# Deeper gathered-row buffering in the routed-expert phase: three extra row slots and a new gather issue order

A Trainium2 kernel in raw Bass, reviewed for correctness before it was run.

## The reference

~~~python
import numpy as np
import jax
import jax.numpy as jnp
def _softmax(x, axis=-1):
    return jax.nn.softmax(x, axis=axis)
def _gelu(x):
    return jax.nn.gelu(x, approximate=True)
def _silu(x):
    return jax.nn.silu(x)
def _sigmoid(x):
    return jax.nn.sigmoid(x)
def _layernorm(x, axis=-1, eps=1e-05):
    m = jnp.mean(x, axis=axis, keepdims=True)
    v = jnp.var(x, axis=axis, keepdims=True)
    return (x - m) / jnp.sqrt(v + eps)
def _scatter_add(tgt, idx, src, axis=0):
    return tgt.at[idx].add(src)
def _segment_sum(src, seg, n):
    return jax.ops.segment_sum(src, seg, n)
kernel_name = 'mk_decoder_preln_d1_seqx_r4_457c2c'
def setup_inputs(seed: int=0):
    np.random.seed(seed)
    _w = jnp.asarray
    def _rec_inputs():
        import jax
        import jax.numpy as jnp
        _rk = jax.random.key(seed)
        x = -0.000125 + 0.9999 * jax.random.normal(jax.random.fold_in(_rk, 1), (4, 512, 512), jnp.float32)
        _lenS = 512 - jax.random.randint(jax.random.fold_in(_rk, 7), (4,), 0, max(1, 512 // 4) + 1, jnp.int32)
        _lenS2 = 512 - jax.random.randint(jax.random.fold_in(_rk, 8), (4,), 0, max(1, 512 // 4) + 1, jnp.int32)
        itok_BxS_13_99985 = jax.random.randint(jax.random.fold_in(_rk, 11), (4, 512), 13, 99986, jnp.int32)
        _ctx_2048P = jax.random.normal(jax.random.fold_in(_rk, 12), (4, 16, 512), jnp.float32)
        _ctx_2048c = jax.random.dirichlet(jax.random.fold_in(_rk, 512), 0.3 * jnp.ones((16,), jnp.float32), (4, 512))
        _ctx_2048t = jnp.einsum('bsk,bkd->bsd', _ctx_2048c, _ctx_2048P)
        _ctx_2048t = _ctx_2048t * jax.lax.rsqrt(jnp.mean(jnp.square(_ctx_2048t)) + 1e-12) * 0.953939
        ctx_2048 = 6.82029e-06 + 0.0200006 * (_ctx_2048t + 0.3 * jax.random.normal(jax.random.fold_in(_rk, 612), (4, 512, 512), jnp.float32))
        return (x, itok_BxS_13_99985, ctx_2048)
    x, itok_BxS_13_99985, ctx_2048 = _rec_inputs()
    def _L0_attn_setup():
        import jax, jax.numpy as jnp
        import numpy as np
        B, N, DIM = (2, 512, 512)
        H, DH = (16, 128)
        SOFTCAP = 50.0
        SCALE = DH ** (-0.5)
        key = jax.random.key(seed)
        k1, k2, k3, k4 = jax.random.split(key, 4)
        s = 1.0 / np.sqrt(DIM)
        x = jax.random.normal(k1, (B, N, DIM), dtype=jnp.float32)
        w_qkv = jax.random.normal(k2, (DIM, 3 * H * DH), dtype=jnp.float32) * s
        w_gates = jax.random.normal(k3, (DIM, H), dtype=jnp.float32) * s
        w_out = jax.random.normal(k4, (H * DH, DIM), dtype=jnp.float32) * s
        return {'x': x, 'w_qkv': w_qkv, 'w_gates': w_gates, 'w_out': w_out}
    _L0_attn_all = _L0_attn_setup()
    _L0_attn_in = {k: v for k, v in _L0_attn_all.items() if k in ('w_qkv', 'w_gates', 'w_out')}
    del _L0_attn_all
    def _L0_xattn_setup():
        import jax, jax.numpy as jnp
        import numpy as np
        B, S, D = (4, 1024, 512)
        E = 4
        F = 2048 // E
        VOCAB = 25000
        key = jax.random.key(seed)
        k1, k2, k3, k4, k5 = jax.random.split(key, 5)
        hidden_states = jax.random.normal(k1, (B, S, D), dtype=jnp.float32)
        token_ids = jax.random.randint(k2, (B, S), 0, VOCAB, dtype=jnp.int64)
        Wg = jax.random.normal(k3, (E, F, D), dtype=jnp.float32) * 0.02
        Wu = jax.random.normal(k4, (E, F, D), dtype=jnp.float32) * 0.02
        Wd = jax.random.normal(k5, (E, D, F), dtype=jnp.float32) * 0.02
        return {'hidden_states': hidden_states, 'token_ids': token_ids, 'Wg': Wg, 'Wu': Wu, 'Wd': Wd}
    _L0_xattn_all = _L0_xattn_setup()
    _L0_xattn_in = {k: v for k, v in _L0_xattn_all.items() if k in ()}
    del _L0_xattn_all
    def _L0_ffn_setup():
        import jax, jax.numpy as jnp
        import numpy as np
        H = 512
        I = 352
        E = 8
        TOP_K = 2
        N_SHARED = 2
        I_SH = I * N_SHARED
        NORM_TOPK = True
        def _moe_forward(hidden_states, gate_w, expert_gate, expert_up, expert_down, shared_gate, shared_up, shared_down):
            bsz, seq_len, hdim = hidden_states.shape
            x = hidden_states.reshape(-1, hdim)
            logits = x @ gate_w.T
            probs = jax.nn.softmax(logits, axis=-1)
            routing_weights, selected = jax.lax.top_k(probs, TOP_K)
            if NORM_TOPK:
                routing_weights = routing_weights / (routing_weights.sum(axis=-1, keepdims=True) + 1e-20)
            combine = jnp.sum(jax.nn.one_hot(selected, E, dtype=routing_weights.dtype) * routing_weights[..., None], axis=1)
            g_sh = x @ shared_gate.T
            u_sh = x @ shared_up.T
            out = jax.nn.silu(g_sh) * u_sh @ shared_down.T
            g = jnp.einsum('nh,eih->nei', x, expert_gate)
            u = jnp.einsum('nh,eih->nei', x, expert_up)
            y = jnp.einsum('nei,ehi->neh', jax.nn.silu(g) * u, expert_down)
            out = out + jnp.einsum('neh,ne->nh', y, combine)
            return out.reshape(bsz, seq_len, hdim)
        key = jax.random.key(seed)
        ks = jax.random.split(key, 8)
        s = 0.02
        return {'hidden_states': jax.random.normal(ks[0], (1, 256, H), dtype=jnp.float32), 'gate_w': jax.random.normal(ks[1], (E, H), dtype=jnp.float32) * s, 'expert_gate': jax.random.normal(ks[2], (E, I, H), dtype=jnp.float32) * s, 'expert_up': jax.random.normal(ks[3], (E, I, H), dtype=jnp.float32) * s, 'expert_down': jax.random.normal(ks[4], (E, H, I), dtype=jnp.float32) * s, 'shared_gate': jax.random.normal(ks[5], (I_SH, H), dtype=jnp.float32) * s, 'shared_up': jax.random.normal(ks[6], (I_SH, H), dtype=jnp.float32) * s, 'shared_down': jax.random.normal(ks[7], (H, I_SH), dtype=jnp.float32) * s}
    _L0_ffn_all = _L0_ffn_setup()
    _L0_ffn_in = {k: v for k, v in _L0_ffn_all.items() if k in ('gate_w', 'expert_gate', 'expert_up', 'expert_down', 'shared_gate', 'shared_up', 'shared_down')}
    del _L0_ffn_all
    return {'x': x, 'itok_BxS_13_99985': itok_BxS_13_99985, 'ctx_2048': ctx_2048, 'L0_attn_w_qkv': _L0_attn_in['w_qkv'], 'L0_attn_w_gates': _L0_attn_in['w_gates'], 'L0_attn_w_out': _L0_attn_in['w_out'], 'L0_ffn_gate_w': _L0_ffn_in['gate_w'], 'L0_ffn_expert_gate': _L0_ffn_in['expert_gate'], 'L0_ffn_expert_up': _L0_ffn_in['expert_up'], 'L0_ffn_expert_down': _L0_ffn_in['expert_down'], 'L0_ffn_shared_gate': _L0_ffn_in['shared_gate'], 'L0_ffn_shared_up': _L0_ffn_in['shared_up'], 'L0_ffn_shared_down': _L0_ffn_in['shared_down']}
def reference(x, itok_BxS_13_99985, ctx_2048, L0_attn_w_qkv, L0_attn_w_gates, L0_attn_w_out, L0_ffn_gate_w, L0_ffn_expert_gate, L0_ffn_expert_up, L0_ffn_expert_down, L0_ffn_shared_gate, L0_ffn_shared_up, L0_ffn_shared_down):
    import jax
    import jax.numpy as jnp
    def _L0_attn_ref(x, w_qkv, w_gates, w_out):
        import jax, jax.numpy as jnp
        import numpy as np
        B, N, DIM = (2, 512, 512)
        H, DH = (16, 128)
        SOFTCAP = 50.0
        SCALE = DH ** (-0.5)
        b, n, _ = x.shape
        qkv = (x @ w_qkv).reshape(b, n, 3, H, DH).transpose(2, 0, 3, 1, 4)
        q, k, v = (qkv[0], qkv[1], qkv[2])
        q = q * SCALE
        sim = jnp.einsum('bhid,bhjd->bhij', q, k)
        sim = jnp.tanh(sim / SOFTCAP) * SOFTCAP
        mask_value = -jnp.finfo(sim.dtype).max
        causal_mask = jnp.triu(jnp.ones((n, n), dtype=bool), 1)
        sim = jnp.where(causal_mask, mask_value, sim)
        attn = jax.nn.softmax(sim, axis=-1)
        out = jnp.einsum('bhij,bhjd->bhid', attn, v)
        gates = jax.nn.sigmoid(x @ w_gates)
        out = out * gates.transpose(0, 2, 1)[..., None]
        out = out.transpose(0, 2, 1, 3).reshape(b, n, H * DH) @ w_out
        return out
    def _L0_xattn_ref(hidden_states, token_ids, Wg, Wu, Wd):
        import jax, jax.numpy as jnp
        import numpy as np
        B, S, D = (4, 1024, 512)
        E = 4
        F = 2048 // E
        VOCAB = 25000
        tokens_per_expert = VOCAB // E
        tid = jnp.clip(token_ids, 0, VOCAB - 1)
        expert_ids = jnp.minimum(tid // tokens_per_expert, E - 1)
        out = jnp.zeros_like(hidden_states)
        for e in range(E):
            g = jax.nn.silu(jnp.einsum('bsd,fd->bsf', hidden_states, Wg[e]))
            u = jnp.einsum('bsd,fd->bsf', hidden_states, Wu[e])
            y = jnp.einsum('bsf,df->bsd', g * u, Wd[e])
            out = jnp.where((expert_ids == e)[..., None], y, out)
        return out
    def _L0_ffn_ref(hidden_states, gate_w, expert_gate, expert_up, expert_down, shared_gate, shared_up, shared_down):
        import jax, jax.numpy as jnp
        import numpy as np
        H = 512
        I = 352
        E = 8
        TOP_K = 2
        N_SHARED = 2
        I_SH = I * N_SHARED
        NORM_TOPK = True
        def _moe_forward(hidden_states, gate_w, expert_gate, expert_up, expert_down, shared_gate, shared_up, shared_down):
            bsz, seq_len, hdim = hidden_states.shape
            x = hidden_states.reshape(-1, hdim)
            logits = x @ gate_w.T
            probs = jax.nn.softmax(logits, axis=-1)
            routing_weights, selected = jax.lax.top_k(probs, TOP_K)
            if NORM_TOPK:
                routing_weights = routing_weights / (routing_weights.sum(axis=-1, keepdims=True) + 1e-20)
            combine = jnp.sum(jax.nn.one_hot(selected, E, dtype=routing_weights.dtype) * routing_weights[..., None], axis=1)
            g_sh = x @ shared_gate.T
            u_sh = x @ shared_up.T
            out = jax.nn.silu(g_sh) * u_sh @ shared_down.T
            g = jnp.einsum('nh,eih->nei', x, expert_gate)
            u = jnp.einsum('nh,eih->nei', x, expert_up)
            y = jnp.einsum('nei,ehi->neh', jax.nn.silu(g) * u, expert_down)
            out = out + jnp.einsum('neh,ne->nh', y, combine)
            return out.reshape(bsz, seq_len, hdim)
        return _moe_forward(hidden_states, gate_w, expert_gate, expert_up, expert_down, shared_gate, shared_up, shared_down)
    x = x + _L0_attn_ref(_layernorm(x, axis=-1), L0_attn_w_qkv, L0_attn_w_gates, L0_attn_w_out)
    x = x + _L0_xattn_ref(_layernorm(x, axis=-1), itok_BxS_13_99985, ctx_2048, ctx_2048, ctx_2048)
    x = x + _L0_ffn_ref(_layernorm(x, axis=-1), L0_ffn_gate_w, L0_ffn_expert_gate, L0_ffn_expert_up, L0_ffn_expert_down, L0_ffn_shared_gate, L0_ffn_shared_up, L0_ffn_shared_down)
    return x
_drawn_inputs = setup_inputs
def setup_inputs(seed=0):
    import zlib
    import numpy as np
    out = dict(_drawn_inputs(seed))
    spreads = {}
    factors = {}
    for name, (base, spread) in spreads.items():
        noise = np.random.default_rng([zlib.crc32(name.encode()), seed]).standard_normal(out[name].shape)
        drawn = base * np.exp(spread * noise) if base else spread * noise
        out[name] = jnp.asarray(drawn.astype(out[name].dtype))
    for name, factor in factors.items():
        out[name] = (out[name] * factor).astype(out[name].dtype)
    return out
~~~

## The kernel before

This version passed the check below.

Parts that the change does not touch are left out, as marked.

~~~python
from contextlib import ExitStack
import concourse.bass as bass
from concourse import mybir
F32 = mybir.dt.float32
F32R = mybir.dt.float32r
ALU = mybir.AluOpType
ACT = mybir.ActivationFunctionType
P = 128
BATCH, SEQ, D = 4, 512, 512
T = BATCH * SEQ
KC = D // P
TILES = T // P
TB = SEQ // P
HEADS, DH = 16, 128
SOFTCAP = 50.0
SCALE = DH ** -0.5
EPS = 1e-5
PCOLS = sum(SEQ - P * j for j in range(TB))
BLOCK = 32
POFF = {0: 0, 1: SEQ, 3: 2 * SEQ - P, 2: 2 * SEQ}
VOCAB, TOKEN_EXPERTS = 25000, 4
IDS_PER_EXPERT = VOCAB // TOKEN_EXPERTS
PT = TILES // 2
XTILES = TILES + TOKEN_EXPERTS - 1
XBEFORE = (TILES - TB) - (TOKEN_EXPERTS - 1)
XEARLY = TILES - TB + TOKEN_EXPERTS
CLASSES = 3 * TOKEN_EXPERTS
FULL_STEPS = 3
EARLY_FROM, LATE_FROM = 6, 12
LATE = 3
EXPERTS, TOPK, INNER = 8, 2, 352
SHARED = 2 * INNER
ETILES = TOPK * T // P + EXPERTS - 1
ETABLE = ETILES + ETILES % 2
IC = -(-INNER // P)
SC = -(-SHARED // P)
GROUPS = HEADS // TB
U = HEADS * BATCH
CT_COLS = TOKEN_EXPERTS * KC * D
SH_COLS, SH_REST = D, SHARED - D
SH_WIDTH = 2 * D + -(-(2 * SH_REST + EXPERTS) // 64) * 64
SH_UP_COLS, SH_DOWN_COLS = KC * SH_WIDTH, SC * D
UP, DOWN = KC * 2 * INNER, IC * D
EXP_AT = CT_COLS + SH_UP_COLS + SH_DOWN_COLS
PRE_JOBS, PRE_JOB = 34, 1536
PRE_COLS = PRE_JOBS * PRE_JOB
assert PRE_COLS >= EXP_AT + EXPERTS * (UP + DOWN)
def build(nc, x, token_ids, wqk_in, wv_in, wgates, wo_in, pre, out):
    with ExitStack() as ctx:
        I32, U32 = mybir.dt.int32, mybir.dt.uint32
        SBUF0, ALIGN = 16512, 64
        OPERANDS, OPERAND_ALIGN = 192, 256
# ... lines 53 to 64 left out
        def sem(name):
            return ctx.enter_context(nc.semaphore(name))
        bank = [ctx.enter_context(nc.psum_tensor(f"bank{i}", [P, 512], F32)) for i in range(8)]
        sb = Region(SBUF0)
        resid = sb("resid", [P, TILES, D])
        ident = sb("ident", [P, P])
        earlier = sb("earlier", [P, P])
        ones = sb("ones", [P, P])
# ... lines 73 to 83 left out
        rows_at = sb.at
        rows = sb("rows", [P, TB, D])
        xT_odd = Region(rows_at)("xT_odd", [P, 2, KC, P], F32R)
        first_region = sb.at
# ... lines 88 to 93 left out
        x3_late = sb("x3_late", [P, PT, D])
        routing_at = sb.at
        weights_at = first_region + 4 * TILES * D
        sb = Region(weights_at)
        expert_w = sb("expert_w", [P, 2, 2 * (UP + DOWN)], F32R)
        second_region = weights_at + 4 * 2 * (UP + DOWN)
        sb = Region(second_region)
        sh_up_hi = sb("sh_up_hi", [P, KC, SH_WIDTH], F32R)
        sh_up_lo = sb("sh_up_lo", [P, KC, SH_WIDTH], F32R)
        sh_down_hi = sb("sh_down_hi", [P, SC, D], F32R)
        sh_down_lo = sb("sh_down_lo", [P, SC, D], F32R)
        raw_at = sb.at
        x3_early = sb("x3_early", [P, PT, D])
        xT_hi = sb("xT_hi", [P, KC, P], F32R)
        xT_lo = sb("xT_lo", [P, KC, P], F32R)
        act_sb = sb("act_sb", [P, SHARED])
        aT_hi = sb("aT_hi", [P, SC, P], F32R)
        aT_lo = sb("aT_lo", [P, SC, P], F32R)
        assert sb.at <= nc.sbuf_usable_end
        early_acts = Region(raw_at)("early_acts", [P, LATE_FROM - 1 - EARLY_FROM, SHARED])
        mid_acts = Region(weights_at)("mid_acts", [P, EARLY_FROM - FULL_STEPS, SHARED])
        sb = Region(second_region + 4 * 2 * (UP + DOWN))
        aT_hi_late = sb("aT_hi_late", [P, SC, P], F32R)
        aT_lo_late = sb("aT_lo_late", [P, SC, P], F32R)
        assert sb.at <= second_region + 4 * 2 * KC * SH_WIDTH
        sb = Region(first_region)
        late_acts = sb("late_acts", [P, LATE, SHARED])
        aT_hi_odd = sb("aT_hi_odd", [P, SC, P], F32R)
        aT_lo_odd = sb("aT_lo_odd", [P, SC, P], F32R)
        assert sb.at <= routing_at
        sb = Region(second_region)
        place_hot = sb("place_hot", [P, TOPK * TILES, P], F32R)
        tile_hot = sb("tile_hot", [P, TOPK * TILES, ETABLE])
        tile_vals = sb("tile_vals", [P, TOPK * TILES, 3 * ETABLE], F32R)
        NE = EXPERTS * TILES
        class Routing:
            def __init__(self, name, at):
                self.region = sb = Region(at)
                self.chosen, self.running, self.ahead, self.places, self.above, self.restart = (
                    sb(f"{name}_{n}", [P, NE]) for n in ("chosen", "running", "ahead", "places", "above", "restart"))
                self.tile_of = sb(f"{name}_tile_of", [P, ETILES, EXPERTS - 1])
                self.tile_f = sb(f"{name}_tile_f", [P, ETILES])
                self.slot_f = sb(f"{name}_slot_f", [P, TILES])
                self.full, self.upto, self.base = (sb(f"{name}_{n}", [P, EXPERTS]) for n in ("full", "upto", "base"))
        by_router = Routing("by_router", routing_at)
        sb = by_router.region
        logits = sb("logits", [P, NE])
        choice = [sb(f"choice{c}", [P, NE]) for c in range(TOPK)]
        best = sb("best", [P, TILES, 8])
        best_at = sb("best_at", [P, TILES, 8], U32)
        best_f = sb("best_f", [P, TILES, TOPK])
        odd_f = sb("odd_f", [P, ETILES])
        share = sb("share", [P, TOPK, TILES])
        share_hi = sb("share_hi", [P, TOPK, TILES], F32R)
# ... lines 148 to 150 left out
        slot_at = sb("slot_at", [P, 2, TOPK * TILES])
        ids_f = sb("ids_f", [P, 2, ETILES])
        weights_e = sb("weights_e", [P, ETILES])
        row_max = sb("row_max", [P, TILES])
        row_sum = sb("row_sum", [P, TILES])
        ids_e = sb("ids_e", [P, ETILES], U32)
        expert_e = sb("expert_e", [P, ETILES], I32)
        loads_e = sb("loads_e", [P, ETILES], I32)
        place_e = sb("place_e", [P, ETILES], I32)
        expert_end = sb("expert_end", [P, EXPERTS], I32)
        assert sb.at <= weights_at
        def x3(t):
            return x3_early[:, t, :] if t < PT else x3_late[:, t - PT, :]
        sb = Region(second_region)
        xn = rows
        causal = sb("causal", [P, 2, P])
        gate_den = sb("gate_den", [P, TILES, HEADS])
# ... lines 168 to 203 left out
        wqk_parts = nc.dram_tensor("wqk_parts", (HEADS, 2, P, 2 * KC * DH), F32, kind="Internal").ap()
        wo_parts = nc.dram_tensor("wo_parts", (HEADS, P, 2 * D), F32, kind="Internal").ap()
        wv_parts = nc.dram_tensor("wv_parts", (GROUPS, P, 2 * KC * D), F32, kind="Internal").ap()
        pre_parts = nc.dram_tensor("pre_parts", (P, 2, PRE_COLS), F32, kind="Internal").ap()
        xn_rows = nc.dram_tensor("xn_rows", (T, D), F32, kind="Internal").ap()
        xs = nc.dram_tensor("xs", (XTILES * P, D), F32, kind="Internal").ap()
        xs_out = nc.dram_tensor("xs_out", (XTILES * P, D), F32, kind="Internal").ap()
        x3_rows = nc.dram_tensor("x3_rows", (T + P, D), F32, kind="Internal").ap()
# ... lines 212 to 224 left out
        """ + " ".join(f"{ph}_{n}" for ph in "xse" for n in ("xT_ready", "xT_hi", "xT_lo", "up", "silu", "act", "aT_ready", "aT_hi", "aT_lo", "y", "y_out"))
        names += " " + " ".join(f"{n}{j}" for n in ("x_row", "e_row", "x_y_stored") for j in range(2))
        S = {n: sem(n) for n in names.split()}
        scat = [S[f"scat{i}"] for i in range(TB)]
        gath = [S[f"gath{i}"] for i in range(PT)]
        XT, AT, YB, X_LAST = 4, 5, 7, 6
        XT_DVE = (6, 3)
        NSUMS = SEQ // BLOCK * (P // BLOCK) * TB
        sums = bank[6][:, 0:NSUMS].rearrange("p (c a j) -> p c a j", a=P // BLOCK, j=TB)
        totals = bank[6][0:BLOCK, NSUMS:NSUMS + SEQ // BLOCK]
        FIRST_ROUTED = 12
        ZTILES = 4
        NCH = {"x": KC, "s": SC, "e": IC}
        SH_BANKS = ((0, SH_COLS), (SH_COLS, SH_COLS), (2 * SH_COLS, 2 * SH_REST + EXPERTS))
        ACT_PARTS = ((0, SH_COLS), (SH_COLS, SHARED))
        HALVES = {"x": 1, "s": 2, "e": 1}
        WIDTH = {"x": D, "s": INNER, "e": INNER}
        NSTEPS = {"x": XTILES, "s": TILES, "e": ETILES}
# ... lines 243 to 257 left out
                step(g // 4, g % 4)
            with engine.Fori(first, end) as i:
                for j in range(4):
                    step(i, j)
            for g in range(4 * end, stop):
                step(g // 4, g % 4)
        TURNED_FROM = 4
        TAIL_BANKS = ((0, 1, 2, 3), (1, 2, 3, 1))
        X_FIRST, LAST_AT = 7, 3
        def third_bank(u):
            return 7 if u + 2 <= U - TB else 0
        FIRST_BANKS = (2, 3, 4, 6)
        FIRST_GROUPS = ((0, 2), (2, 3), (3, 4))
        FIRST_V = (0, 1, 5, 7)
        WARM = 24
        LN_LAST = 2 * BATCH + len(FIRST_GROUPS) - 1
        WG_LO = 32
        LN_X, LN_IN = 2, 5
        XN_TURN = LN_IN + 5
        def v_tile(u):
            return u + TB - 1 if 1 <= u <= U - TB else None
        def v_before(u):
            return min(TB + max(u - 1, 0), U)
        SH_PIECES = 2 * (2 * KC + 4)
        E_ROWS, E_AHEAD = 4, 6
        FIRST_DVE = 6
        def by_dve(g):
            return g >= FIRST_DVE and g % 4 != 1
        def xT_bank(ph, g):
            of = XT_DVE[g % 2] if ph == "e" and by_dve(g) else XT
            return bank[of][:, :].rearrange("p (k n) -> p k n", k=KC)
        LAST_PARTS = ((0, SEQ), (SEQ, SEQ), (2 * SEQ, 2 * P))
        PRE_SLOTS = [u for u in range(HEADS + 2, U) if u % TB != 1][:PRE_JOBS]
        CT_JOBS = -(-CT_COLS // PRE_JOB)
        def pre_job(u):
            return PRE_SLOTS.index(u) if u in PRE_SLOTS else None
        def xnT_slot(u):
            b, h = divmod(u, HEADS)
            t = h - XN_TURN
            return TB * (b + 1) + t if b + 1 < BATCH and 0 <= t < TB else None
        def gates_slot(u):
            b, h = divmod(u, HEADS)
            return b + 1 if b + 1 < BATCH and h == XN_TURN + TB else None
        block = ctx.enter_context(nc.Block())
        xv = x.rearrange("(t p) d -> p t d", p=P)
        ov = out[0:T].rearrange("(t p) d -> p t d", p=P)
        def triple(out_ap, a_hi, a_lo, b_hi, b_lo, first, last):
            nc.tensor.matmul(out_ap, a_hi, b_hi, start=first, stop=False)
            nc.tensor.matmul(out_ap, a_hi, b_lo, start=False, stop=False)
            return nc.tensor.matmul(out_ap, a_lo, b_hi, start=False, stop=last)
        QUADS = P // BLOCK
        def every(row, k):
            return row.rearrange("p (m k) -> p k m", k=KC)[:, k, :]
        def load_turned(tile, source, done):
            for r in range(QUADS):
                nc.sync.dma_start(tile[r * BLOCK:(r + 1) * BLOCK, :].rearrange("x (a q) -> x a q", a=QUADS),
                                  source[:, r * P:(r + 1) * P].rearrange("(a x) q -> x a q", x=BLOCK)).then_inc(done, 16)
        def plain(split):
            return split.bitcast(F32)
        def act_of(t):
# ... lines 318 to 323 left out
            if t == LATE_FROM - 1:
                return rows[:, 2:4, :].rearrange("p a d -> p (a d)")[:, 0:SHARED]
            return late_acts[:, t - LATE_FROM, :]
        PLACES = [*range(LATE_FROM), TILES - 1, *range(LATE_FROM, TILES - 1)]
        LATE_AT = TILES - LATE
        LATE_BANKS = (3, 0, 1)
# ... lines 330 to 340 left out
        LN_GROUPS = ((0,), (1, 2, 3)) + tuple(tuple(range(TB * b, TB * b + TB)) for b in range(1, BATCH))
        HALF = P // 2
# ... lines 343 to 346 left out
        LAST_PARTS_X = ((0, KC // 2), (KC // 2, KC))
# ... lines 348 to 354 left out
        def _(sp):
# ... lines 356 to 405 left out
            for u in range(U):
# ... lines 407 to 467 left out
                if u == U - TB + 1:
                    sp.wait_ge(S["pv_ready"], U - TB)
                    load_ct(1)
            sp.wait_ge(S["zero_filled_x"], 16 * len(fills))
            def load_row(ph, source, g, j):
                load_turned(rows[:, j, :], source[bass.ds(g * P, P)], S[f"{ph}_row{j}"])
            def load_plain(ph, source, g, j):
                sp.dma_start(rows[:, j, :], source[g * P:(g + 1) * P]).then_inc(S[f"{ph}_row{j}"], 16)
            def store_y(ph, target, g, j):
                sp.wait_ge(S[f"{ph}_y_out"], g + 1)
                sp.dma_start(target[bass.ds(g * P, P)], rows[:, 2 + j, :]).then_inc(S[f"{ph}_y_stored{j}"], 16)
            def step(ph, source, target, i, j, first=False, load=True):
                g = 2 * i + j
# ... lines 481 to 503 left out
            def store_x3(t):
                sp.wait_ge(S["x3_ready"], t + 1)
                sp.dma_start(x3_rows[t * P:(t + 1) * P], x3(t)).then_inc(S[f"x3_stored{t % 2}"], 16)
            def turn_x3(t):
                sp.wait_ge(S[f"x3_stored{t % 2}"], 16 * (t // 2) + 16)
# ... lines 509 to 549 left out
            for e in range(2, EXPERTS):
                load_expert(e)
            sp.wait_ge(S["e_added"], 16 * ETILES)
            for n in range(LATE):
                sp.dma_start(resid[:, LATE_FROM + n, :], ov[:, LATE_FROM + n, :]).then_inc(S[f"late_loaded{n}"], 16)
# ... lines 555 to 559 left out
        def _(pool):
            nc.gpsimd.memset(ident[:, :], 0.0).then_inc(S["const_ready"], 1)
            nc.gpsimd.memset(neghalf[:, :], -0.5).then_inc(S["const_ready"], 1)
            pool.wait_ge(S["const_ready"], 2)
            nc.gpsimd.affine_select(out=ident[:, :], in_=ident[:, :], compare_op=ALU.not_equal, fill=1.0, base=0,
                                    pattern=[[-1, P]], channel_multiplier=1).then_inc(S["const_ready"], 1)
            def rsqrt(n, lo=0, hi=TB):
                pool.wait_ge(S["ln_eps"], n + 1)
                nc.gpsimd.tensor_tensor(rstd[:, lo:hi], vareps[:, lo:hi], neghalf[:, lo:hi], ALU.pow).then_inc(S["ln_rstd"], 1)
            def low(raw, hi, lo, hi_done, n, done):
                pool.wait_ge(S[hi_done], n)
                nc.gpsimd.tensor_tensor(lo, raw, hi.bitcast(F32), ALU.subtract).then_inc(S[done], 1)
            def low_qk(v, c):
                low(wqk_raw[:, c, :, :], wqk_hi[:, c, :, :], wqk_lo[:, c, :, :], "wqk_hi_done", 2 * v + c + 1, "wqk_split")
# ... lines 574 to 589 left out
            low_qk(0, 1)
            nc.gpsimd.memset(causal[:, :, :], 1.0).then_inc(S["const_ready"], 1)
            nc.gpsimd.memset(earlier[:, :], 1.0).then_inc(S["const_ready"], 1)
            nc.gpsimd.memset(ones[:, :], 1.0).then_inc(S["const_ready"], 1)
            nc.gpsimd.iota(iota[:, :], [[1, P]], base=0, channel_multiplier=0, allow_small_or_imprecise_dtypes=True).then_inc(S["const_ready"], 1)
            nc.gpsimd.memset(zeros[:, :], 0.0).then_inc(S["zeros_ready"], 1)
            nc.gpsimd.iota(token[:, :, :], [[0, TOPK], [P, TILES]], base=1, channel_multiplier=1, allow_small_or_imprecise_dtypes=True).then_inc(S["zeros_ready"], 1)
            nc.gpsimd.iota(spare[:, :], [[1, 1]], base=T + 1, channel_multiplier=1, allow_small_or_imprecise_dtypes=True).then_inc(S["zeros_ready"], 1)
            pool.wait_ge(S["const_ready"], 7)
            nc.gpsimd.affine_select(out=causal[:, :, :], in_=causal[:, :, :], compare_op=ALU.is_ge, fill=0.0, base=0,
# ... lines 600 to 603 left out
            def mask(u):
                pool.wait_ge(S["exp_done"], u + 1)
                for diagonal in (probs[:, 0:2 * SEQ].rearrange("p (a c) -> p a c", a=2)[:, :, 0:P],
                                 probs[:, POFF[3]:POFF[3] + 2 * P].rearrange("p (a c) -> p a c", a=2)):
                    nc.gpsimd.tensor_tensor(diagonal, diagonal, causal[:, :, :], ALU.mult).then_inc(S["masked"], 1)
            def scatter_x(b, i):
                pool.wait_ge(S["xr_ready"], TB * b + i + 1)
                nc.gpsimd.indirect_dma_start(xs, bass.IndirectOffsetOnAxis(slot_x[:, TB * b + i:TB * b + i + 1], 0), xrows[:, i, :], None).then_inc(scat[i], 16)
            ln = len(FIRST_GROUPS)
            for u in range(U):
# ... lines 614 to 638 left out
            pool.wait_ge(S["exp_done"], last + 1)
            nc.gpsimd.tensor_tensor(probs[:, 0:P], probs[:, 0:P], causal[:, 0, :], ALU.mult).then_inc(S["masked"], 1)
            rsqrt(ln)
            for i in range(TB):
# ... lines 643 to 650 left out
            for n, (to, part, first) in enumerate(pieces):
# ... lines 652 to 654 left out
                for at in (0, half):
                    nc.gpsimd.dma_start(flat[:, at:at + half], pre_parts[:, part, first + at:first + at + half]).then_inc(S["sh_loaded"], 16)
            def gather_x(t):
                if t >= 2:
                    pool.wait_ge(gath[(t - 2) % PT], 16 * ((t - 2) // PT) + 16)
                tiles = XEARLY if t < PT else XTILES
                nc.gpsimd.indirect_dma_start(x3(t), None, xs_out[0:tiles * P, :], bass.IndirectOffsetOnAxis(slot_x[:, t:t + 1], 0)).then_inc(gath[t % PT], 16)
            pool.wait_ge(S["sh_loaded"], 16 * SH_PIECES)
            nc.gpsimd.memset(plain(sh_down_lo[0:HALF, SC - 1, :]), 0.0).then_inc(S["sh_zeroed"], 1)
            for j in range(2):
                pool.wait_ge(S[f"x_y_stored{j}"], 16 * len(range(j, XEARLY, 2)))
            for t in range(TB):
                gather_x(t)
            rsqrt(LN_LAST)
            for t in range(TB, PT - 1):
                gather_x(t)
            rsqrt(LN_LAST + 1)
            gather_x(PT - 1)
            for j in range(2):
                pool.wait_ge(S[f"x_y_stored{j}"], 16 * len(range(j, XTILES, 2)))
            gather_x(PT)
            rsqrt(LN_LAST + 2)
            for t in range(PT + 1, TILES):
                gather_x(t)
            for k in range(3, len(LN_GROUPS)):
                rsqrt(LN_LAST + k)
            def gather(g):
                if g < 2:
                    pool.wait_ge(S["s_xT_ready"], TILES - 1 + g)
                else:
                    pool.wait_ge(S[f"e_row{g % 2}"], 16 * (g // 2))
                if g >= E_ROWS:
                    pool.wait_ge(S["e_xT_ready"], g - E_ROWS + 1)
                nc.gpsimd.indirect_dma_start(rows[:, g % E_ROWS, :], None, x3_rows, bass.IndirectOffsetOnAxis(ids_e[:, g:g + 1], 0)).then_inc(S[f"e_row{g % 2}"], 16)
            def add_rows(g):
                pool.wait_ge(S["e_y_out"], g + 1)
                if g:
                    pool.wait_ge(S["e_added"], 16 * g)
                nc.gpsimd.indirect_dma_start(out, bass.IndirectOffsetOnAxis(ids_e[:, g:g + 1], 0), x3_early[:, g % E_ROWS, :], None, compute_op=ALU.add).then_inc(S["e_added"], 16)
            pool.wait_ge(S["spare_filled"], 32)
            for j in range(2):
                pool.wait_ge(S[f"x3_stored{j}"], 16 * (TILES // 2))
            pool.wait_ge(S["ids_ready"], 1)
            for g in range(E_AHEAD):
                gather(g)
            pool.wait_ge(S["stored"], 16 * (LATE_AT + 1))
            for g in range(ETILES):
                if g + E_AHEAD < ETILES:
                    gather(g + E_AHEAD)
                add_rows(g)
        @block.scalar
        def _(act):
            def high_v(g, k):
                if g == 0:
                    act.wait_ge(S[f"wv_first{k}"], 16)
                else:
                    act.wait_ge(S["wv_loaded"], 16 * g)
                    act.wait_ge(S["vt_ready"], TB * g)
                    act.wait_ge(S["wv_stored"], 16 * g)
                nc.scalar.activation(wv_hi[:, k, :], wv_raw[:, k, :], ACT.Copy).then_inc(S["wv_hi_done"], 1)
            def high_qk(v, c):
                act.wait_ge(S["wqk_loaded"], 16 * v + 16)
                if v:
                    act.wait_ge(S["k_ready" if c else "q_ready"], v)
                    act.wait_ge(S["wqk_stored"], 16 * v)
                nc.scalar.activation(wqk_hi[:, c, :, :], wqk_raw[:, c, :, :], ACT.Copy).then_inc(S["wqk_hi_done"], 1)
            def high_wo(w):
                act.wait_ge(S["wo_loaded"], 16 * w + 16)
                if w >= 2:
                    act.wait_ge(S["y_ready"], TB * (w - 1))
                    act.wait_ge(S["wo_stored"], 16 * w)
                nc.scalar.activation(wo_hi[:, w % 2, :], wo_raw[:, :], ACT.Copy).then_inc(S["wo_hi_done"], 1)
            def high_pre(j):
# ... lines 728 to 829 left out
            def y_copy(ph, i, j, wait=True, of=YB):
                act.wait_ge(S[f"{ph}_y"], 2 * i + j + 1)
                if wait:
                    act.wait_ge(S[f"{ph}_y_stored{j}"], 16 * i)
                nc.scalar.activation(rows[:, 2 + j, :], bank[of][:, :], ACT.Copy).then_inc(S[f"{ph}_y_out"], 1)
            def y_copy_e(g):
                act.wait_ge(S["e_y"], g + 1)
                if g >= E_ROWS:
                    act.wait_ge(S["e_added"], 16 * (g - E_ROWS + 1))
                nc.scalar.activation(x3_early[:, g % E_ROWS, :], bank[YB][:, :], ACT.Copy).then_inc(S["e_y_out"], 1)
            def aT_high_last():
                act.wait_ge(S["x_aT_ready"], XTILES)
# ... lines 842 to 850 left out
            def step(ph, i, j, first=False, last=False, wait=True):
                g = 2 * i + j
                W = WIDTH[ph]
# ... lines 854 to 879 left out
            def xT_high_s(t):
                act.wait_ge(S["s_xT_ready"], t + 1)
                if t >= 2:
                    act.wait_ge(S["s_up"], 2 * t - 2)
                nc.scalar.activation(xT_of(t)[0], bank[XT][:, :].rearrange("p (k n) -> p k n", k=KC), ACT.Copy).then_inc(S["s_xT_hi"], 1)
            def feed_forward(ph, begun=False):
                n = NSTEPS[ph]
# ... lines 887 to 899 left out
            def silu_s(g, half):
                act.wait_ge(S["s_up"], 2 * g + half + 1)
                if half == 0:
# ... lines 903 to 908 left out
                    if g == LATE_FROM - 1:
                        for j in range(2):
                            act.wait_ge(S[f"x_y_stored{j}"], 16 * len(range(j, XTILES, 2)))
                    if g == LATE_FROM:
                        act.wait_ge(S["s_xT_ready"], TILES - 3)
# ... lines 914 to 949 left out
        def _(dve):
# ... lines 951 to 962 left out
            def ln_apply(n, t, target, done):
                dve.wait_ge(S["ln_rstd"], n + 1)
                i = t % TB
                nc.vector.tensor_scalar(target, resid[:, t, :], meanvar[:, i, 0:1], rstd[:, i:i + 1],
                                        ALU.subtract, ALU.mult).then_inc(S[done], 1)
            def turn(tile, to=bank[XT]):
                return nc.vector.transpose(to[:, :], tile.rearrange("p (a y k) -> p k a y", a=QUADS, y=BLOCK))
            def count(w, prefix, prefix_done):
# ... lines 971 to 1255 left out
                    weights_ready("up_loaded", g)
                dve.wait_ge(S[f"{ph}_xT_hi"], g + 1)
                nc.vector.tensor_tensor(xT_lo[:, :, :], xT_bank(ph, g), xT_hi[:, :, :].bitcast(F32), ALU.subtract).then_inc(S[f"{ph}_xT_lo"], 1)
            def turn_rows_x(i, j):
                dve.wait_ge(S["x_xT_lo"], 2 * i + j)
                dve.wait_ge(S[f"x_row{j}"], 16 * QUADS * i + (16 if j else 32 - 16 * QUADS))
                turn(rows[:, j, :]).then_inc(S["x_xT_ready"], 1)
            def turn_x3(t):
                dve.wait_ge(S["s_xT_lo"], t)
                dve.wait_ge(S[f"x3_turned{t % 2}"], 16 * QUADS * (t // 2 - TURNED_FROM // 2) + 16 * QUADS)
                turn(x3(t)).then_inc(S["s_xT_ready"], 1)
            def shared_add(n):
                if n >= LATE_AT:
                    dve.wait_ge(S[f"late_loaded{n - LATE_AT}"], 16)
                dve.wait_ge(S["s_y"], n + 1)
                row = resid[:, PLACES[n], :]
                nc.vector.tensor_tensor(row, bank[y_bank(n)][:, :], row, ALU.add).then_inc(S["s_y_out"], 1)
            def turn_row_parts_e(t, lo, hi):
                if lo == 0:
                    dve.wait_ge(S[f"e_row{t % 2}"], 16 * (t // 2) + 16)
                    dve.wait_ge(S["e_xT_lo"], t - 1)
                to = xT_bank("e", t)
                for n in range(lo, hi):
                    i, q = n // QUADS, n % QUADS
                    part = rows[i * BLOCK:(i + 1) * BLOCK, t % E_ROWS, :].rearrange("p (k n) -> p k n", k=KC)[:, :, q * BLOCK:(q + 1) * BLOCK]
                    last = nc.vector.transpose(to[q * BLOCK:(q + 1) * BLOCK, :, i * BLOCK:(i + 1) * BLOCK], part)
                if hi == QUADS * QUADS:
                    last.then_inc(S["e_xT_ready"], 1)
            def step(ph, g, j=0, first=False, last=False, between=None):
                W, H = WIDTH[ph], HALVES[ph]
                for i in range(H):
                    dve.wait_ge(S[f"{ph}_silu"], H * g + i + 1)
                    part = act_sb[:, i * W:i * W + W]
                    if ph == "e":
                        nc.vector.scalar_tensor_tensor(out=part, in0=bank[1][:, 0:W], scalar=weights_e[:, g:g + 1], in1=part, op0=ALU.mult, op1=ALU.mult).then_inc(S["e_act"], 1)
                    else:
                        nc.vector.tensor_tensor(part, part, bank[X_FIRST if first else 0][:, 0:W], ALU.mult).then_inc(S["x_act"], 1)
                if not last:
                    xT_low(ph, g + 1)
                if ph == "e" and first:
                    shared_add(LATE_AT - 1)
                if between:
                    between()
                if ph == "e":
                    weights_ready("down_loaded", g)
                last_x = last and ph == "x"
                parts = LAST_PARTS_X if last_x else aT_parts(ph)
                for n, (c0, c1) in enumerate(parts):
                    w = chunk(ph, c0)[1]
                    of = last_bank(c0, c1) if last_x else aT_bank(ph, c0, c1, w)
                    read = n + 1 if last_x else sum(p[0] // KC <= c0 // KC for p in parts)
                    dve.wait_ge(S[f"{ph}_aT_hi"], len(aT_parts(ph)) * g + read)
                    nc.vector.tensor_tensor(aT_lo[0:w, c0:c1, :], of, aT_hi[0:w, c0:c1, :].bitcast(F32), ALU.subtract).then_inc(S[f"{ph}_aT_lo"], 1)
            def add_x(t):
                dve.wait_ge(gath[t % PT], 16 * (t // PT) + 16)
                row = resid[:, t, :]
                nc.vector.tensor_tensor(row, row, x3(t), ALU.add).then_inc(S["x_added"], 1)
            def stats_3(t):
                dve.wait_ge(S["x_added"], t + 1)
# ... lines 1315 to 1321 left out
            def xT_low_s(t):
                dve.wait_ge(S["s_xT_hi"], t + 1)
                hi, lo = xT_of(t)
                nc.vector.tensor_tensor(lo, bank[XT][:, :].rearrange("p (k n) -> p k n", k=KC), hi.bitcast(F32), ALU.subtract).then_inc(S["s_xT_lo"], 1)
            xT_low("x", 0)
            y_factors(U - 2)
# ... lines 1328 to 1430 left out
            def read_table():
# ... lines 1432 to 1434 left out
                link(nc.vector.scalar_tensor_tensor(out=ids_f[:, 1, :], in0=table[:, 0:ETILES], scalar=-1.0, in1=ids_f[:, 0, :], op0=ALU.add, op1=ALU.add))
                nc.vector.tensor_copy(ids_e[:, :], ids_f[:, 1, :]).then_inc(S["ids_ready"], 1)
                link(nc.vector.tensor_copy(weights_e[:, :], table[:, ETABLE:ETABLE + ETILES]))
                link(nc.vector.tensor_tensor(weights_e[:, :], table[:, 2 * ETABLE:2 * ETABLE + ETILES], weights_e[:, :], ALU.add))
# ... lines 1439 to 1532 left out
        def _(pe):
            def count_ahead(chosen, to, n):
                pe.wait_ge(S["chosen_ready"], n)
                nc.tensor.matmul(to[:, 0:NE], earlier[:, :], chosen[:, :], start=True, stop=True)
                nc.tensor.matmul(to[:, NE:2 * NE], ones[:, :], chosen[:, :], start=True, stop=True).then_inc(S["prefix_ready"], 1)
            def transpose_xn(t, to):
                pe.wait_ge(S["xn_ready"], t + 1)
# ... lines 1540 to 1722 left out
            def down(ph, g, hi, lo, second, between=None, to=YB, parts=None):
# ... lines 1724 to 1726 left out
                for c in range(NCH[ph]):
# ... lines 1728 to 1730 left out
                    for n, (c0, _) in enumerate(parts):
                        if c == c0:
                            pe.wait_ge(S[f"{ph}_aT_lo"], len(aT_parts(ph)) * g + n + 1)
                    last = triple(bank[to][:, :], aT_hi[0:w, c, :], aT_lo[0:w, c, :], hi(c, w), lo(c, w), c == 0, c == NCH[ph] - 1)
                last.then_inc(S[f"{ph}_y"], 1)
# ... lines 1736 to 1803 left out
            def transpose_act_s(n):
# ... lines 1805 to 1808 left out
                for c in range(SC - 1):
                    nc.tensor.transpose(aT_s(n, c, c + 1)[:, 0, :], of[:, c * P:c * P + P], ident[:, :])
                nc.tensor.transpose(aT_s(n, SC - 1, SC)[:, 0, :], of[:, SHARED - P:SHARED], ident[:, :]).then_inc(S["s_aT_ready"], 1)
            def down_s(n, between={}):
                if 0 < n < LATE_AT:
# ... lines 1814 to 1820 left out
                        pe.wait_ge(S["s_aT_lo"], 3 * n + 1 + c // KC)
                    triple(to[:, :], hi[:, c, :], lo[:, c, :], sh_down_hi[:, c, :], sh_down_lo[:, c, :], c == 0, False)
                pe.wait_ge(S["s_aT_lo"], 3 * n + 3)
                if SC - 1 in between:
                    between[SC - 1]()
                nc.tensor.matmul(to[:, :], hi[:, SC - 1, :], sh_down_hi[:, SC - 1, :], start=False, stop=False)
                nc.tensor.matmul(to[:, :], hi[:, SC - 1, :], sh_down_lo[:, SC - 1, :], start=False, stop=True).then_inc(S["s_y"], 1)
            def slot_table():
                pe.wait_ge(S["chosen_ready"], 3)
                n = TOPK * TILES
                for i in range(n):
                    last = nc.tensor.matmul(bank[2][:, 0:3 * ETABLE], place_hot[:, i, :], tile_vals[:, i, :], start=(i == 0), stop=(i == n - 1))
                last.then_inc(S["table_ready"], 1)
            def place(g):
                return pe.value_load(place_e[0:1, bass.ds(g, 1)], min_val=0, max_val=1)
            def e_up(g, p, first=False, between=None):
                products = [[lambda k, at=part + c * INNER: expert_w[:, bass.ds(p, 1), at + 2 * INNER * k:at + 2 * INNER * k + INNER].rearrange("p a n -> p (a n)")
                             for part in (0, UP)] for c in range(2)]
                up("e", g, products, first, between)
            def e_down(g, p, second, between=None):
                down("e", g, *[lambda c, w, at=part: expert_w[0:w, bass.ds(p, 1), at + c * D:at + c * D + D].rearrange("p a n -> p (a n)")
                               for part in (2 * UP, 2 * UP + DOWN)], second, between)
            def transpose_rows_e(i, j):
                pe.wait_ge(S[f"e_row{j % 2}"], 32 * i + 16 * (j // 2) + 16)
                for k in range(KC):
                    last = nc.tensor.transpose(bank[XT][:, k * P:k * P + P], rows[:, j % 4, k * P:k * P + P], ident[:, :])
                last.then_inc(S["e_xT_ready"], 1)
            def e_step(i, j, first=False, second=True, early=False):
                g = 4 * i + j
                following = []
                if first:
                    following.append(place(g + 1))
                else:
                    p = place(g - 1)
                    if early or not by_dve(2 * E_ROWS + j + 1):
                        transpose_rows_e(i, j + 1)
                    e_down(g - 1, p, second, lambda: following.append(place(g + 1)))
                transpose_act("e", g)
                e_up(g + 1, following[0])
            def first_rows_e():
                pe.wait_ge(S["s_y_out"], LATE_AT - 1)
                transpose_rows_e(0, 0)
            def first_up_e():
                pe.wait_ge(S["route_e_done"], 1)
                e_up(0, place(0), first=True)
                transpose_rows_e(0, 1)
            pe.wait_ge(S["sh_zeroed"], 1)
            for g in range(TILES):
                up_s(g, (lambda: transpose_act_s(0)) if g == 1 else None)
                if 1 <= g <= FULL_STEPS:
# ... lines 1871 to 1888 left out
            e_step(0, 3, early=True)
            by_fours(pe, e_step, 4, ETILES - 2)
            last = ETILES - 1
            if not by_dve(last):
                transpose_rows_e(last // 4, last % 4)
# ... lines 1894 to 1905 left out
def kernel(x, itok_BxS_13_99985, ctx_2048, L0_attn_w_qkv, L0_attn_w_gates, L0_attn_w_out, L0_ffn_gate_w, L0_ffn_expert_gate, L0_ffn_expert_up, L0_ffn_expert_down, L0_ffn_shared_gate, L0_ffn_shared_up, L0_ffn_shared_down):
# ... lines 1907 to 1935 left out
    args = [nc.dram_tensor(n, a.shape, mybir.dt.from_np(a.dtype), kind="ExternalInput").ap() for n, a in arrays.items()]
    args.append(nc.dram_tensor("out", (T + P, D), F32, kind="ExternalOutput").ap())
# ... lines 1938 to 1941 left out
~~~

## The change

The routed-expert steps gather 128 token rows per tile into four slots of `rows`, and each gather has to wait until the tile four places earlier has been transposed. The change adds three slots, `more_rows`, in space that the shared expert's up weights no longer need. Tiles with `g % 4` in `DEEP = (0, 2, 3)` then alternate between two slots, with a reuse distance of eight. Residue 1 keeps a single slot, because TensorE transposes it inside a runtime loop with a fixed address. Gathers of the deep residues are issued eight steps ahead, those of residue 1 still six.

~~~diff
--- before.py
+++ after.py
@@ -114,8 +114,10 @@
         mid_acts = Region(weights_at)("mid_acts", [P, EARLY_FROM - FULL_STEPS, SHARED])
         sb = Region(second_region + 4 * 2 * (UP + DOWN))
         aT_hi_late = sb("aT_hi_late", [P, SC, P], F32R)
         aT_lo_late = sb("aT_lo_late", [P, SC, P], F32R)
+        DEEP = (0, 2, 3)
+        more_rows = sb("more_rows", [P, len(DEEP), D])
         assert sb.at <= second_region + 4 * 2 * KC * SH_WIDTH
         sb = Region(first_region)
         late_acts = sb("late_acts", [P, LATE, SHARED])
         aT_hi_odd = sb("aT_hi_odd", [P, SC, P], F32R)
@@ -278,9 +280,16 @@
             return u + TB - 1 if 1 <= u <= U - TB else None
         def v_before(u):
             return min(TB + max(u - 1, 0), U)
         SH_PIECES = 2 * (2 * KC + 4)
-        E_ROWS, E_AHEAD = 4, 6
+        E_ROWS = 4
+        def row_depth(g):
+            return 2 * E_ROWS if g % E_ROWS in DEEP else E_ROWS
+        def gathered_after(g):
+            return g - (8 if g % E_ROWS in DEEP else 6)
+        def rows_e(g):
+            at = g % E_ROWS
+            return rows[:, at, :] if g % row_depth(g) < E_ROWS else more_rows[:, DEEP.index(at), :]
         FIRST_DVE = 6
         def by_dve(g):
             return g >= FIRST_DVE and g % 4 != 1
         def xT_bank(ph, g):
@@ -682,11 +691,11 @@
                 if g < 2:
                     pool.wait_ge(S["s_xT_ready"], TILES - 1 + g)
                 else:
                     pool.wait_ge(S[f"e_row{g % 2}"], 16 * (g // 2))
-                if g >= E_ROWS:
-                    pool.wait_ge(S["e_xT_ready"], g - E_ROWS + 1)
-                nc.gpsimd.indirect_dma_start(rows[:, g % E_ROWS, :], None, x3_rows, bass.IndirectOffsetOnAxis(ids_e[:, g:g + 1], 0)).then_inc(S[f"e_row{g % 2}"], 16)
+                if g >= row_depth(g):
+                    pool.wait_ge(S["e_xT_ready"], g - row_depth(g) + 1)
+                nc.gpsimd.indirect_dma_start(rows_e(g), None, x3_rows, bass.IndirectOffsetOnAxis(ids_e[:, g:g + 1], 0)).then_inc(S[f"e_row{g % 2}"], 16)
             def add_rows(g):
                 pool.wait_ge(S["e_y_out"], g + 1)
                 if g:
                     pool.wait_ge(S["e_added"], 16 * g)
@@ -694,14 +703,16 @@
             pool.wait_ge(S["spare_filled"], 32)
             for j in range(2):
                 pool.wait_ge(S[f"x3_stored{j}"], 16 * (TILES // 2))
             pool.wait_ge(S["ids_ready"], 1)
-            for g in range(E_AHEAD):
-                gather(g)
+            for g in range(ETILES):
+                if gathered_after(g) < 0:
+                    gather(g)
             pool.wait_ge(S["stored"], 16 * (LATE_AT + 1))
             for g in range(ETILES):
-                if g + E_AHEAD < ETILES:
-                    gather(g + E_AHEAD)
+                for t in range(g, ETILES):
+                    if gathered_after(t) == g:
+                        gather(t)
                 add_rows(g)
         @block.scalar
         def _(act):
             def high_v(g, k):
@@ -1276,9 +1287,9 @@
                     dve.wait_ge(S["e_xT_lo"], t - 1)
                 to = xT_bank("e", t)
                 for n in range(lo, hi):
                     i, q = n // QUADS, n % QUADS
-                    part = rows[i * BLOCK:(i + 1) * BLOCK, t % E_ROWS, :].rearrange("p (k n) -> p k n", k=KC)[:, :, q * BLOCK:(q + 1) * BLOCK]
+                    part = rows_e(t)[i * BLOCK:(i + 1) * BLOCK, :].rearrange("p (k n) -> p k n", k=KC)[:, :, q * BLOCK:(q + 1) * BLOCK]
                     last = nc.vector.transpose(to[q * BLOCK:(q + 1) * BLOCK, :, i * BLOCK:(i + 1) * BLOCK], part)
                 if hi == QUADS * QUADS:
                     last.then_inc(S["e_xT_ready"], 1)
             def step(ph, g, j=0, first=False, last=False, between=None):
@@ -1841,10 +1852,11 @@
                 down("e", g, *[lambda c, w, at=part: expert_w[0:w, bass.ds(p, 1), at + c * D:at + c * D + D].rearrange("p a n -> p (a n)")
                                for part in (2 * UP, 2 * UP + DOWN)], second, between)
             def transpose_rows_e(i, j):
                 pe.wait_ge(S[f"e_row{j % 2}"], 32 * i + 16 * (j // 2) + 16)
+                row = rows_e(E_ROWS * i + j) if isinstance(i, int) else rows[:, j % E_ROWS, :]
                 for k in range(KC):
-                    last = nc.tensor.transpose(bank[XT][:, k * P:k * P + P], rows[:, j % 4, k * P:k * P + P], ident[:, :])
+                    last = nc.tensor.transpose(bank[XT][:, k * P:k * P + P], row[:, k * P:k * P + P], ident[:, :])
                 last.then_inc(S["e_xT_ready"], 1)
             def e_step(i, j, first=False, second=True, early=False):
                 g = 4 * i + j
                 following = []
~~~

## The check

The check is the build for the chip, then a run in the instruction-level simulator with its race detector on. The run must end, and the outputs must be finite and agree with the reference within bounds. The ways it can end:

A. it passes
B. a data race: two accesses to the same memory (SBUF, PSUM or DRAM) that nothing orders, a PSUM bank conflict among them
C. a semaphore race: a wait that different increments can meet, or an increment or clear that is not ordered with a wait and can change what the wait sees
D. deadlock or hang: instructions wait on each other for ever, whether the build finds the cycle, the simulator stops, or the run times out
E. NaN or inf turns up in an output or on the way
F. wrong values: finite, but they differ from the reference by more than the check allows
G. a read of memory that was never written or still holds another tile's data, or an access out of bounds
H. the build refuses the kernel: no space, an operand or instruction that the hardware rules do not allow, or a check of the builder such as low-precision accumulation
I. the chip stops the program with an error

## The review, before the run

**Placement of `more_rows`.** `UP + DOWN` is 2816 + 1536 = 4352, so expert slot 1 fills `second_region` up to +34816. `aT_hi_late` and `aT_lo_late` take 3072 bytes each, to +40960. `more_rows` takes 3 · 512 · 4 = 6144, to +47104.

The bound `second_region + 4 * 2 * KC * SH_WIDTH` is 4 · 2 · 4 · 1472 = 47104, so the fit is exact. Any rounding of the start would trip the assert. Every size here is a multiple of 256, and `rows` is 8192 bytes, so the offsets hold if `rows` starts at 192 modulo 256 (`OPERANDS, OPERAND_ALIGN = 192, 256`). `Region` itself is not shown. This is the place that deserves the least trust.

**Aliases.** The new bytes lie in the tail of `sh_up_lo`. `place_hot`, `tile_hot` and `tile_vals` end at 16384 + 5120 + 15360 = +36864, below +40960. `sh_down_hi` starts at +47104.

The last readers of `sh_up_lo` are the `up_s(15)` matmuls. The first writer of `more_rows` is gather 4, behind `pool.wait_ge(S["ids_ready"], 1)`. That semaphore follows `table_ready`, raised by TensorE in `slot_table`, which needs the router logits of every tile and so follows `up_s(15)` in TensorE order. Ordered.

**Slot mapping.** Tiles 0, 2, 3, 8, 10, 11 go to `rows`; 4, 6, 7, 12, 14, 15 go to `more_rows`; 1, 5, 9 go to `rows[:, 1]`. Gather, VectorE turn and static TensorE transpose all use `rows_e`.

In the `Fori`, `i` is symbolic and the fallback is `rows[:, j % E_ROWS, :]`. There only `j + 1 = 1` passes `not by_dve(2 * E_ROWS + j + 1)`, which is the residue with one slot. The static early steps transpose tiles 2, 3 and 4; tile 4 resolves to `more_rows[:, 0]`, as gathered.

**Reuse.** Gather t waits for `e_xT_ready >= t - row_depth(t) + 1`. Tile 8 waits for 1 (tile 0 turned), 9 for 6 (tile 5), 12 for 5 (tile 4), 14 for 7 (tile 6). Each names the slot's previous tenant.

TensorE and VectorE share this semaphore. TensorE turns tile 4i+1 after `e_up(4i)`, which needs tile 4i's operands. The reverse pair, 4i+1 before 4i+2, rests partly on hidden VectorE placement. The old gather of t guaranteed only t−3 transposes, so the change removes no ordering that pair relied on.

**Issue order and `e_row`.** Gathers run 0–7, then 8, 10, 9, 11, 12, 14, 13, 15 and so on. Evens and odds each stay in order. `wait_ge(S[f"e_row{g % 2}"], 16 * (g // 2))` holds each gather until its predecessor of the same parity has landed: 10 waits for 80, 9 for 64, 11 for 80. One gather per semaphore is in flight, so the consumers' threshold `16 * (t // 2) + 16` names one DMA. Every t up to 38 is issued once; 38 goes at g = 30 and 37 at g = 31.

**Deadlock.** Gathers 6 and 7 now precede the `stored` wait, but they need only gathers 4 and 5. Gather 5 waits for two transposes, as before. Gather 9 is still issued at g = 3 and waits for tile 5's transpose, which precedes `e_down(3)` in TensorE order and does not need `add_rows(3)`. The other gathers move earlier or stay.

**Lost implicit ordering.** Turns 6 and 7 enter banks 6 and 3 without the old `stored` wait behind their gathers. `turn_row_parts_e` still waits for `e_xT_lo >= t - 1`, so TensorE is already past transposing tile 4. `stored` guards `out` before the accumulating DMAs, and that wait still precedes `add_rows(0)`.

**Shapes and numerics.** `rows_e(t)[i * BLOCK:(i + 1) * BLOCK, :]` slices a view as `load_turned` already does. Each new slot receives all 128 × 512 values before it is read. dtype and arithmetic are unchanged.

Chances: A 88, B 3, C 1, D 2, E 0.5, F 1, G 0.5, H 3.5, I 0.5.

Forecast: A

## The result

The version passed the check. It also gave the right result on a Trainium2 chip.

## An earlier try

An earlier version of this change failed with a data race:

~~~text
RaceCondition: Single-core race (core 0)
WRITE(more_rows_89) without proper synchronization with prior op WRITE(expert_w_68) that updates up_loaded to 32, but this WRITE only waited on up_loaded >= 0. Both are SDMA packets (numbered per (queue, engine) ring, over the whole run, in the order their producers registered them): prior is packets on HWDGE queue of SP (qSPDynamicHW) engines 0,1,2,3,4,5,6,7,8,9,10,11,12,13,14,15 (#543 on engine 0); current is packets on SWDGE queue 0 (qPoolDynamic) engines 0,1,2,3,4,5,6,7,8,9,10,11,12,13,14,15 (#60 on engine 0): different DMA queues, and nothing but a waited semaphore orders packets across q [cut]
Prior Instruction I-1140 :  SP DMACopy wait:S[up_loaded]>=16 out=[dt.float32@expert_w_68_set+8704:[[17408, 128], [2816, 2], [1, 2816]]] in=[dt.float32@pre_parts_set+21504:[[52224, 256], [1, 1], [1, 2816]]] queue=qSPDynamicHW mode=Copy oob_is_err=True cce_op=AluOpType.bypass single_packet=False ant_dge_precooked=False  update:S[up_loaded]+=16
[cut]
~~~

From that version to this one:

~~~diff
--- before.py
+++ after.py
@@ -109,31 +109,30 @@
         act_sb = sb("act_sb", [P, SHARED])
         aT_hi = sb("aT_hi", [P, SC, P], F32R)
         aT_lo = sb("aT_lo", [P, SC, P], F32R)
         assert sb.at <= nc.sbuf_usable_end
         early_acts = Region(raw_at)("early_acts", [P, LATE_FROM - 1 - EARLY_FROM, SHARED])
         mid_acts = Region(weights_at)("mid_acts", [P, EARLY_FROM - FULL_STEPS, SHARED])
         sb = Region(second_region + 4 * 2 * (UP + DOWN))
         aT_hi_late = sb("aT_hi_late", [P, SC, P], F32R)
         aT_lo_late = sb("aT_lo_late", [P, SC, P], F32R)
+        DEEP = (0, 2, 3)
+        more_rows = sb("more_rows", [P, len(DEEP), D])
         assert sb.at <= second_region + 4 * 2 * KC * SH_WIDTH
         sb = Region(first_region)
         late_acts = sb("late_acts", [P, LATE, SHARED])
         aT_hi_odd = sb("aT_hi_odd", [P, SC, P], F32R)
         aT_lo_odd = sb("aT_lo_odd", [P, SC, P], F32R)
         assert sb.at <= routing_at
         sb = Region(second_region)
         place_hot = sb("place_hot", [P, TOPK * TILES, P], F32R)
         tile_hot = sb("tile_hot", [P, TOPK * TILES, ETABLE])
         tile_vals = sb("tile_vals", [P, TOPK * TILES, 3 * ETABLE], F32R)
-        DEEP = (0, 2, 3)
-        more_rows = Region(second_region)("more_rows", [P, len(DEEP), D])
-        assert len(DEEP) * D <= TOPK * TILES * P
         NE = EXPERTS * TILES
         class Routing:
             def __init__(self, name, at):
                 self.region = sb = Region(at)
                 self.chosen, self.running, self.ahead, self.places, self.above, self.restart = (
                     sb(f"{name}_{n}", [P, NE]) for n in ("chosen", "running", "ahead", "places", "above", "restart"))
                 self.tile_of = sb(f"{name}_tile_of", [P, ETILES, EXPERTS - 1])
                 self.tile_f = sb(f"{name}_tile_f", [P, ETILES])
                 self.slot_f = sb(f"{name}_slot_f", [P, TILES])
@@ -1848,20 +1847,21 @@
             def e_up(g, p, first=False, between=None):
                 products = [[lambda k, at=part + c * INNER: expert_w[:, bass.ds(p, 1), at + 2 * INNER * k:at + 2 * INNER * k + INNER].rearrange("p a n -> p (a n)")
                              for part in (0, UP)] for c in range(2)]
                 up("e", g, products, first, between)
             def e_down(g, p, second, between=None):
                 down("e", g, *[lambda c, w, at=part: expert_w[0:w, bass.ds(p, 1), at + c * D:at + c * D + D].rearrange("p a n -> p (a n)")
                                for part in (2 * UP, 2 * UP + DOWN)], second, between)
             def transpose_rows_e(i, j):
                 pe.wait_ge(S[f"e_row{j % 2}"], 32 * i + 16 * (j // 2) + 16)
+                row = rows_e(E_ROWS * i + j) if isinstance(i, int) else rows[:, j % E_ROWS, :]
                 for k in range(KC):
-                    last = nc.tensor.transpose(bank[XT][:, k * P:k * P + P], rows[:, j % 4, k * P:k * P + P], ident[:, :])
+                    last = nc.tensor.transpose(bank[XT][:, k * P:k * P + P], row[:, k * P:k * P + P], ident[:, :])
                 last.then_inc(S["e_xT_ready"], 1)
             def e_step(i, j, first=False, second=True, early=False):
                 g = 4 * i + j
                 following = []
                 if first:
                     following.append(place(g + 1))
                 else:
                     p = place(g - 1)
                     if early or not by_dve(2 * E_ROWS + j + 1):
~~~

## Which parts matter

Each of these was run through the same check:

- the change without its part at lines 686 to 688 (from `if g >= E_ROWS:`) of the kernel before: read memory that it had not written, or went out of bounds ("RuntimeError: Attempt to read data for sbuf tensor more_rows_83 (id: 40) accessed memory that's potentially conflicting with /   - sh_up_lo_70 (line 62, ")

## Why

**Placement decides most.** In the earlier try, `more_rows` was placed by `Region(second_region)`. `second_region` is `weights_at + 4 * 2 * (UP + DOWN)`, which is exactly where slot 1 of `expert_w` begins. The tool reported a gather's write to `more_rows` against an SP load into `expert_w` at element 8704 = 2 · (2816 + 1536), the start of that slot. The gather had waited on `up_loaded >= 0`, that is, not at all. The assert in that try compared the size with `place_hot` only and never looked at `expert_w`.

The passing version starts after `aT_lo_late`. Slot 1 ends at +34816 from `second_region`, the two late buffers end at +40960, and `more_rows` ends at +47104. The bound `second_region + 4 * 2 * KC * SH_WIDTH` is also +47104. No expert load reaches the new bytes, so no wait on `up_loaded` is needed.

**The former tenant.** These bytes are the tail of `sh_up_lo`. The left-out run confirms it: its message names `more_rows_83` against `sh_up_lo_70`. The gathers into the new slots sit behind `pool.wait_ge(S["ids_ready"], 1)`. That follows the slot table, which needs the logits of every tile and so follows the last read of `sh_up_lo`. The full chain runs through left-out lines, but the race detector accepted it.

**Writer and readers must agree.** Three places now name the slot through `rows_e`: the gather, the VectorE turn, and the TensorE transpose when `i` is an int. With the gather's wait and target put back, the readers looked in `more_rows` while every gather wrote `rows`, and the check stopped on bytes that still belonged to `sh_up_lo`.

The earlier try also lacked the `rows_e` line in `transpose_rows_e`. `e_step(0, 3, early=True)` calls `transpose_rows_e(0, 4)`, which would have read `rows[:, 0]`, while gather 4 writes `more_rows[:, 0]`. The race was reported first, so that slip alone is not run.

**The runtime loop.** A symbolic `i` cannot alternate slots through Python arithmetic. In the loop only residue 1 satisfies `not by_dve(2 * E_ROWS + j + 1)`, and residue 1 is not in `DEEP`. The fallback `rows[:, j % E_ROWS, :]` is therefore its only slot. Adding 1 to `DEEP` would first trip the size assert, since a fourth slot would end at +49152; with room for it, the gathers would send every second such tile elsewhere (not run).

**Reuse.** A gather that reuses a slot waits for `g - row_depth(g) + 1` turns. With the turns in tile order, tile 12 waits for 5, so tile 4 is turned, and tile 9 waits for 6, so tile 5 is turned. Keeping the distance 4 in the wait would hold a deep slot's gather longer than its bytes need. Using 8 for residue 1 would allow an overwrite of an unread tile (neither run on its own).

**Counts.** The issue order 0–7, 8, 10, 9, 11, … keeps evens and odds each ascending. `wait_ge(S[f"e_row{g % 2}"], 16 * (g // 2))` then leaves one gather in flight per semaphore, and a reader's threshold means its own tile.

The runs do not test the new order, the depths or the loop fallback one at a time. They also do not show whether the deeper buffering is faster.

## On a chip

This version also gave the right result on a Trainium2 chip, so for the inputs run there the outcome is settled. The Trainium skill's page "DMA: Bandwidth & Descriptors" says that two DMAs in flight on one semaphore can meet a threshold before the first has fully landed. The code avoids that by waiting for the previous gather of the same parity; speed is not shown.

## The review in hindsight

The forecast was right. The step that decided it was the placement sum: "expert slot 1 fills `second_region` up to +34816", followed by the end of `more_rows` at +47104. That separates the new slots from the expert loads, exactly where the earlier try raced. The second deciding step was naming the old tenant, "The new bytes lie in the tail of `sh_up_lo`", which the left-out run confirms by name. The remark that "Gather, VectorE turn and static TensorE transpose all use `rows_e`" covers the slip that this run produced.

It put the least trust in placement, which is where the earlier try failed. Its stated worry was rounding inside `Region`, though, rather than an overlap with a live buffer.

One real gap: the alias list omits the earlier tenants that also start at `second_region`, such as `causal` and `gate_den`. Whether they reach +40960 depends on left-out lines. No fault followed. The ordering of the shared `e_xT_ready` increments was left partly open, and the review said so.

## What to carry to other kernels

When a buffer is placed over space thought to be free, list every tensor whose byte range overlaps it and find who still reads or writes there, background loads included; an assert against one neighbour says nothing about the others. When a ring gains slots, change the writer, every reader and the reuse wait together. Check too that code in a runtime loop, where the index is symbolic, still names the slot that the writer uses.
